# A change to a kernel

A Trainium2 kernel in raw Bass. Each change is traced through the code before it is run; then its result is given, and at the end why.

## The inputs

From the reference program:

~~~python
kernel_name = 'mk_macaron_d2_jaxref_r8_ed6a13'
~~~

The reference program's inputs, by name, type and shape:

~~~text
L0_attn_x: float32 [4, 256, 256]
L0_attn_Wq: float32 [2048, 256]
L0_attn_Wk: float32 [512, 256]
L0_attn_Wv: float32 [512, 256]
L0_attn_Wo: float32 [256, 2048]
L0_ffn_w_gate_up: float32 [2048, 256]
L0_ffn_w_down: float32 [256, 1024]
L1_attn_W_qkv: float32 [768, 256]
L1_attn_W_o: float32 [256, 256]
L1_ffn_gate_w: float32 [8, 256]
L1_ffn_w_gate: float32 [8, 256, 176]
L1_ffn_w_up: float32 [8, 256, 176]
L1_ffn_w_down: float32 [8, 176, 256]
L1_ffn_sw_gate: float32 [256, 704]
L1_ffn_sw_up: float32 [256, 704]
L1_ffn_sw_down: float32 [704, 256]
L1_ffn_shared_gate_w: float32 [256, 1]
~~~

## The kernel

This version passes the check below. Parts that the changes do not touch are left out, as marked.

~~~python
import math
from contextlib import ExitStack
import concourse.bass as bass
from concourse import mybir
P = 128
D = 256
KD = D // P
NB = 4
S = 256
TOK = NB * S
TT = TOK // P
HALF = TOK // 2
TPH = HALF // P
UPH = 2
INTER = 1024
JF = INTER // P
E, I_EXP, I_SH = 8, 176, 704
# ... lines 18 to 34 left out
RU = KV0 + H0
H1, DH1 = 16, 16
# ... lines 37 to 43 stand in the diff
SW = 2.0 ** 10
SH = 2.0 ** 5
SQ = 2.0 ** 4
SP = 2.0 ** 10
A_N, B_N, C_N, D_N = GLU + D, 4 * D, GLU, D
F32, F16, BF16, I32 = mybir.dt.float32, mybir.dt.float16, mybir.dt.bfloat16, mybir.dt.int32
ALU = mybir.AluOpType
ACT = mybir.ActivationFunctionType
AX = mybir.AxisListType
# ... lines 53 to 60 left out
def macaron(nc, x_in, wa_in, wb_in, wc_in, wd_in, wg_in, rope0_in, rope1_in, mask_in, idf_in,
            tri_in, sel_in, out):
    ds = bass.ds
    ctx = ExitStack()
    with ctx:
# ... lines 66 to 69 left out
        WA = sb("WA", [P, A_N * (JF + 1)], F32)
        WB = sb("WB", [P, B_N * (JF + 1)], F32)
# ... lines 72 to 83 left out
        X = sb("X", [P, TT, D], F32)
        XT = sb("XT", [P, 2, KD, TOK], F16)
        XN = sb("XN", [P, NB, 2, ROW], F32)
# ... lines 87 to 100 left out
        ARENA = sb("ARENA", [P, 4736], F32)
# ... lines 102 to 107 left out
        PT1 = ARENA[:, 1152:3456].bitcast(F16).rearrange("p (a s n) -> p a s n", a=6, s=2)
        ROUT = sb("ROUT", [P, 1536], F32)
# ... lines 110 to 137 left out
        MB1 = sb("MB1", [P, 2, 4], BF16)
        R1 = sb("R1", [P, 2, 4], F32)
        VB1 = WA[:, 0:TT * H1 * VC1].bitcast(F16).rearrange("p (s t h n) -> p s t h n", s=2, t=TT, h=H1)
# ... lines 141 to 148 stand in the diff
        XTB = WA[:, 5900:6412].bitcast(F16).rearrange("p (a s k t) -> p a s k t", a=2, s=2, k=KD)
        HTB = WA[0:KH, 6412:6924].bitcast(F16).rearrange("p (a s k t) -> p a s k t", a=2, s=2, k=2)
        YG = [w[:, 6928:8976].rearrange("p (u t k n) -> p u t k n", u=UPH, t=2, k=2) for w in (WA, WB)]
# ... lines 152 to 155 left out
        MASK = sb("MASK", [P, P], BF16)
        IDH = sb("IDH", [P, P], F16)
        IDB = sb("IDB", [P, P], BF16)
# ... lines 159 to 166 left out
        PS = ctx.enter_context(nc.psum_tensor("PS", [P, 8, 512], F32))
# ... lines 168 to 180 left out
        x_sum, bn_half, bn_done = sem("x_sum"), sem("bn_half"), sem("bn_done")
        var_scaled, rstd_done, xn_done = sem("var_scaled"), sem("rstd_done"), sem("xn_done")
        turned, turned_hi, turned_lo = sem("turned"), sem("turned_hi"), sem("turned_lo")
# ... lines 184 to 188 left out
        idx_done, table_done, x_part = sem("idx_done"), sem("table_done"), sem("x_part")
# ... lines 190 to 192 left out
        gathered = [sem(f"gathered{i}") for i in range(NB)]
# ... lines 194 to 206 left out
        qk1_in, v1_in, v1_hi, v1_lo = sem("qk1_in"), sem("v1_in"), sem("v1_hi"), sem("v1_lo")
        rope1_mul, rope1_sum, qk1_hi, qk1_lo = (sem(n) for n in ("rope1_mul", "rope1_sum", "qk1_hi", "qk1_lo"))
        q1_turned, k1_turned, q1_copied, k1_copied = (sem(n) for n in ("q1_turned", "k1_turned", "q1_copied", "k1_copied"))
        scores1, shift1_done, shifted1 = (sem(n) for n in ("scores1", "shift1_done", "shifted1"))
        exp1_done, pt1_hi, pt1_lo = (sem(n) for n in ("exp1_done", "pt1_hi", "pt1_lo"))
        pv1_done, recip1_done, o1_done, proj1_done = (sem(n) for n in ("pv1_done", "recip1_done", "o1_done", "proj1_done"))
        block = ctx.enter_context(nc.Block())
        def after(eng, semaphore, count):
            if not isinstance(count, int) or count > 0:
                eng.wait_ge(semaphore, count)
        TILES = [JF, JF, JS, JS]
        STEPS = [0, 2 * JF, 4 * JF, 4 * JF + 2 * JS, 4 * JF + 4 * JS]
# ... lines 219 to 231 stand in the diff
            hf = u // UPH
            if phase in GLU_OF:
                f = GLU_OF.index(phase)
                eng.wait_ge(down_done, steps_before(f, hf) + TILES[f])
            elif phase == 1:
                eng.wait_ge(proj_done, NS0 * hf + NS0 - 1 + u % UPH)
# ... lines 238 to 242 left out
            return slice(0, P // 2 if last_tile(f, j) else P)
        def weights(f):
# ... lines 245 to 251 stand in the diff
            return SIDE if (n, hf) == (6, 0) else 2 * hf
        def y_tiles(u, phase=None):
# ... lines 254 to 311 left out
        def run_glu(eng, f, hf, step, side, parts=(0, 99)):
# ... lines 313 to 335 left out
        P0, P1 = H0 // 2, H1 // 4
        N_CONST = 3
        def half_of(q, hf):
            return slice(hf * HALF, (hf + 1) * HALF)
# ... lines 340 to 359 stand in the diff
            return QT1B[0][:, pair, :] if pair < 3 else QT1B[1][:, pair - 3, :]
        def even_odd(hf):
            return KZ1[hf].rearrange("p (h e) t -> p h e t", e=2)
# ... lines 363 to 370 left out
        def _(sp):
            x3 = x_in.rearrange("b (t p) d -> p (b t) d", p=P)
            o3 = out.rearrange("b (t p) d -> p (b t) d", p=P)
            sp.dma_start(X[:, 0:TPH, :], x3[:, 0:TPH, :]).then_inc(dma_x[0], 16)
            sp.dma_start(WA[:, A_N:2 * A_N], wa_in[:, 0:A_N]).then_inc(dma_a[0], 16)
            sp.dma_start(WA[:, 2 * A_N:3 * A_N], wa_in[:, A_N:2 * A_N]).then_inc(dma_a[1], 16)
            sp.dma_start(X[:, TPH:, :], x3[:, TPH:, :]).then_inc(dma_x[1], 16)
# ... lines 378 to 380 left out
            for dst, src in ((ROPE0, rope0_in), (ROPE1, rope1_in), (TRI, tri_in)):
                sp.dma_start(dst.ap(), src).then_inc(dma_const, 16)
            sp.dma_start(WB[:, B_N:], wb_in).then_inc(dma_b[0], 16)
            sp.dma_start(WC[:, C_N:], wc_in[:, EXP_TILES * C_N:]).then_inc(dma_c, 16)
            for c, i0, n, e, at in pieces(I_EXP):
                raw = WE[:, (e + 1) * G_N:(e + 2) * G_N].rearrange("p (j n) -> p j n", j=4)
                side = wc_in[:, c * C_N:c * C_N + 2 * D].rearrange("p (j i) -> p j i", j=4)
                sp.dma_start(raw[:, :, at:at + n], side[:, :, i0:i0 + n]).then_inc(dma_g, 16)
            sp.wait_ge(rows_zero, 1)
            sp.wait_ge(base_set, 5)
            for table in XS:
                t3 = table.rearrange("(a p) d -> p a d", p=P)
                sp.dma_start(t3[:, :, 0:D + 1], ROUT[:, 0:D + 1].rearrange("p (o n) -> p o n", o=1)
                             .broadcast_to([P, ROWS // P, D + 1])).then_inc(dma_z, 16)
# ... lines 395 to 424 left out
        def _(pool):
# ... lines 426 to 432 left out
            def turn(n, hf, units=range(UPH)):
                for u in (UPH * hf + i for i in units):
                    c = norm_count(n, u)
                    pool.wait_ge(bn_done, 2 * c + 2)
                    pl.tensor_scalar(RSTD[:, u, 0, :], MV[:, u, :, 1], SX ** -2, EPS * SX ** -2,
                                     ALU.mult, ALU.add).then_inc(var_scaled, 1)
                    pool.wait_ge(var_scaled, c + 1)
                    pl.tensor_tensor(RSTD[:, u, 1, :], RSTD[:, u, 0, :], NHALF[:, :],
                                     ALU.pow).then_inc(rstd_done, 1)
# ... lines 442 to 497 left out
            def rope_sine(r, a):
                pool.wait_ge(rope_swap, 2 * r + 2)
                t2 = T2[:, a, :].rearrange("p (b t) -> p b t", b=2)
                pl.tensor_tensor(t2, t2, ROPE0[:, 1:2, :].broadcast_to([P, 2, S]), ALU.mult).then_inc(rope_sin, 1)
# ... lines 502 to 505 left out
            def step0(hf, p, x):
# ... lines 507 to 515 left out
                pl.tensor_tensor(pr, pr, rs.broadcast_to([P, 2, S]), ALU.mult).then_inc(norm_done, 1)
# ... lines 517 to 531 left out
            def rotated1(t):
                a = t % 2
                pool.wait_ge(rope1_mul, 3 * t + 3)
                pl.tensor_tensor(T1[:, a, :], T1[:, a, :], T2[:, a, :], ALU.add).then_inc(rope1_sum, 1)
            def q1_low(t):
# ... lines 537 to 579 stand in the diff
            pl.memset(ROUT[:, 0:D + 1], 0.0).then_inc(rows_zero, 1)
            pl.iota(IOT[:, :], [[1, 32]], base=0, channel_multiplier=0).then_inc(iota_done, 1)
            pl.iota(IDP[:, :], [[2 * P, ROWS // P + TT]], base=0, channel_multiplier=2).then_inc(iota_done, 1)
# ... lines 583 to 606 left out
            pool.wait_ge(x_sum, 3 * NB + UPH)
# ... lines 608 to 615 left out
        def _(act):
# ... lines 617 to 620 left out
            def split(c, raw, hi, lo, back):
# ... lines 622 to 629 stand in the diff
                                  ACT.Copy).then_inc(turned_hi, 1)
            def routing(n, hf):
                m = ROUTED.index((n, hf))
# ... lines 633 to 676 left out
            def step0(hf, p, x):
                st, r = NS0 * hf + 4 * p + x, RU * hf + KV0 + 2 * p
                more, before = not (isinstance(p, int) and p >= P0 - 1), not (isinstance(p, int) and p in (0, P0))
                if lagged(p, x, 2, P0):
                    act.wait_ge(pt_done, st - 1)
                    after(act, pv_done, st - 3)
                    bank = odd_bank(hf) + 1 if x % 2 else 6
                    sc.activation(PT0[:, x % 2, 0, :], PS[:, bank, :], ACT.Copy, scale=SP).then_inc(pt_hi, 1)
                if lagged(p, x, 0, P0):
                    act.wait_ge(shift_done, st + 1)
                    bank = odd_bank(hf) if x % 2 else 5
# ... lines 688 to 736 left out
            def values1_high(t):
                act.wait_ge(v1_in, t + 1)
                sc.activation(VB1[:, 0, t, :, 0:DH1], PS[:, v_bank(t), 0:D].rearrange("p (h n) -> p h n", n=DH1),
                              ACT.Copy, scale=SQ / (SX * SW)).then_inc(v1_hi, 1)
# ... lines 741 to 750 stand in the diff
                              ACT.Copy).then_inc(qk1_hi, 1)
            def queries1(t):
                act.wait_ge(q1_turned, t + 1)
                q = PS[:, q_bank(t), :].bitcast(F16).rearrange("p (h t) -> p h t", t=P)
                cols = ds(t % TPH * P, P)
                if t < TPH:
                    sc.activation(QT1A[:, :, cols], q, ACT.Copy).then_inc(q1_copied, 1)
                    return
                sc.activation(QT1B[0][:, :, cols], q[:, 0:3, :], ACT.Copy)
# ... lines 760 to 766 stand in the diff
                def tokens_high(b):
                    g = NBK * m + b
                    act.wait_ge(xb_turned, g + 1)
                    after(act, gu_done, g - 1)
# ... lines 771 to 792 left out
                for i in range(NBK + 2):
# ... lines 794 to 800 left out
                        tokens_high(i + 2)
# ... lines 802 to 821 stand in the diff
                    sc.activation(PT1[:, w % 6, 0, :], PS[:, bank, 0:384], ACT.Exp, bias=LNSP[:, :],
                                  scale=SC1 / SQ ** 2).then_inc(pt1_hi, 1)
# ... lines 824 to 846 stand in the diff
            split(*split_a(0))
            turn_high(0, 0)
# ... lines 849 to 876 left out
        def _(dve):
# ... lines 878 to 883 left out
            def part(ins):
                parts[0] += 1
                ins.then_inc(x_part, 1)
                return parts[0]
            def add_shared(m, u):
                y_ready(dve, 3 if m == 0 else 5, u)
                return [part(v.scalar_tensor_tensor(X[:, 2 * u + t, :], y_tiles(u)[:, t, :], SG[:, 2 * u + t:2 * u + t + 1],
                                                    X[:, 2 * u + t, :], ALU.mult, ALU.add)) for t in range(2)]
            def add_expert(u, k, t, done):
                dve.wait_ge(x_part, done)
                return v.scalar_tensor_tensor(X[:, 2 * u + t, :], YG[u // UPH][:, u % UPH, t, k, :],
# ... lines 895 to 902 stand in the diff
                        part(ins)
                ins.then_inc(x_sum, 1)
            def add_phase(phase, u):
# ... lines 906 to 909 left out
                v.scalar_tensor_tensor(X[:, 2 * u:2 * u + 2, :], y_tiles(u, phase), Y_SCALE[phase],
                                       X[:, 2 * u:2 * u + 2, :], ALU.mult, ALU.add).then_inc(x_sum, 1)
            def turn_add(n, u):
                if n:
                    add_phase(n - 1 if n < 5 else 4, u)
            def turn_variance(n, u):
                c, phase = norm_count(n, u), n - 1 if n < 5 else 4
                if n:
                    dve.wait_ge(x_sum, phase * NB + u + 1)
                else:
                    dve.wait_ge(dma_x[u // UPH], 16)
                for t in range(2):
                    v.bn_stats(BST[:, u, t, :], X[:, 2 * u + t, :]).then_inc(bn_half, 1)
                dve.wait_ge(bn_half, 2 * c + 2)
                for t in range(2):
                    v.bn_aggr(MV[:, u, t, :], BST[:, u, t, :]).then_inc(bn_done, 1)
            def turn_stats(n, hf, units=range(UPH)):
                for u in (UPH * hf + i for i in units):
                    turn_add(n, u)
                    turn_variance(n, u)
            def turn_norm(n, hf, units=range(UPH)):
                if n == 4:
                    dve.wait_ge(scattered[hf], 16 * 2 * TPH)
                for u in (UPH * hf + i for i in units):
                    dve.wait_ge(rstd_done, norm_count(n, u) + 1)
# ... lines 935 to 942 stand in the diff
                                    XT[:, 0, :, u * S:(u + 1) * S], ALU.subtract).then_inc(turned_lo, 1)
# ... lines 944 to 955 left out
            def routing_maxima(n, hf):
                l, m = RL[:, :, 0:E], RE[:, 2, :, 0:1]
                at = ROUTED.index((n, hf)) + 1
                if at == 1:
                    dve.wait_ge(dma_z, 64)
                dve.wait_ge(logits, at)
                link(v.tensor_scalar(RL[:, :, 0:GATES], PS[:, route_bank(n, hf), 0:TPH * 16].rearrange("p (t n) -> p t n", t=TPH)
                                     [:, :, 0:GATES], 1 / (SX * SW), None, ALU.mult))
                v.tensor_reduce(m, l, AX.X, ALU.max).then_inc(max_route, 1)
                dve.wait_ge(max_route, at)
# ... lines 966 to 986 left out
            def routing_slots(n, hf):
                at = ROUTED.index((n, hf)) + 1
                dve.wait_ge(prefixed, at)
                count = PS[:, route_bank(n, hf) + 1, 0:(TPH + 1) * E].rearrange("p (t e) -> p t e", e=E)
                ins = v.tensor_tensor(SLB, count[:, 0:TPH, :], K1024[:, :].rearrange("p (o e) -> p o e", o=1)
# ... lines 992 to 1214 left out
            def rotate1(t):
# ... lines 1216 to 1221 left out
                v.tensor_tensor(T1[:, a, :].rearrange("p (h n) -> p h n", n=DH1), ps.rearrange("p (h n) -> p h n", n=DH1),
                                ROPE1[:, t % 2:t % 2 + 1, 0, :].broadcast_to([P, 2 * H1, DH1]),
                                ALU.mult).then_inc(rope1_mul, 1)
                for e in range(2):
                    v.tensor_tensor(t2[:, :, :, e], p2[:, :, :, 1 - e],
                                    sn[:, :, :, e].broadcast_to([P, 2 * H1, DH1 // 2]),
                                    ALU.mult).then_inc(rope1_mul, 1)
            def values1_low(t):
                dve.wait_ge(v1_hi, t + 1)
                v.scalar_tensor_tensor(VB1[:, 1, t, :, 0:DH1],
                                       PS[:, v_bank(t), 0:D].rearrange("p (h n) -> p h n", n=DH1),
                                       SQ / (SX * SW), VB1[:, 0, t, :, 0:DH1], ALU.mult,
# ... lines 1234 to 1318 stand in the diff
            turn_stats(0, 0)
            turn_norm(0, 0)
            split(*split_a(0))
            dve.wait_ge(dma_mask, 16)
            v.tensor_copy(MASK[:, :], T3[:, 0:P]).then_inc(narrowed, 1)
# ... lines 1324 to 1333 left out
            v.tensor_scalar(K128[:, :], KB[:, 0:E], float(P), None, ALU.mult).then_inc(base_set, 1)
            v.tensor_scalar(K1024[:, :], KB[:, 0:E], float(TOK), None, ALU.mult).then_inc(base_set, 1)
# ... lines 1336 to 1364 left out
        def _(pe):
            te = nc.tensor
            def product(dst, left, right, first=True, last=True):
                for n, (a, b) in enumerate(PASSES):
# ... lines 1369 to 1378 stand in the diff
                        for k in range(KD):
                            src = O1S[:, 2 * u + t, k * P:(k + 1) * P] if n == 5 else XN[:, u, t, k * P:(k + 1) * P]
                            ins = te.transpose(PS[:, turn_bank(n, u), k * S + t * P:k * S + (t + 1) * P], src, IDF[:, :])
                    ins.then_inc(turned, 1)
# ... lines 1383 to 1385 left out
            def route_logits(n, hf):
                pe.wait_ge(turned_lo, turn_count(n, UPH * hf + 1) + 1)
# ... lines 1388 to 1395 left out
            def prefix(n, hf):
                at = ROUTED.index((n, hf)) + 1
                pe.wait_ge(sel_done, at)
                out8 = PS[:, route_bank(n, hf) + 1, 0:(TPH + 1) * E]
                mine = MSK[:, TPH * hf:TPH * hf + TPH, :]
                te.matmul(out8[:, 0:TPH * E], LOW[:, :], mine.rearrange("p t e -> p (t e)"), start=True, stop=False,
                          skip_group_check=True)
# ... lines 1403 to 1419 left out
            def glu(f, hf, tail, parts=(0, 99)):
                w, n = weights(f), GLU_TURN[f]
                tok = slice(hf * HALF, (hf + 1) * HALF)
                def step(f, hf, j, a):
                    st = steps_before(f, hf) + j
                    start = isinstance(j, int) and j == 0
                    if start:
                        pe.wait_ge(turned_lo, turn_count(n, UPH * hf + 1) + 1)
                    if (f, hf) == (0, 0):
# ... lines 1429 to 1435 stand in the diff
                        pe.wait_ge(he_done, NBK * (f - 1))
                    after(pe, gated, st if start else st - 1)
# ... lines 1438 to 1458 left out
                def side(f, hf, j):
# ... lines 1460 to 1570 left out
            def attention0(hf, n, th):
# ... lines 1572 to 1603 left out
                for x in range(4):
                    if x == 1:
                        pe.wait_ge(turned_lo, turn_count(n, UPH * th + 1) + 1)
# ... lines 1607 to 1614 left out
            def queries_keys1(t):
                for k in range(KD):
                    ins = product(PS[:, qkv_bank(t), :].rearrange("p (c n) -> p c n", c=2),
                                  lambda s: XT[:, s, k, ds(t * P, P)], lambda s: WD16[:, 3 * k:3 * k + 2, s, :],
                                  k == 0, k == KD - 1)
                ins.then_inc(qk1_in, 1)
            def values1(t):
                for k in range(KD):
                    ins = product(PS[:, v_bank(t), 0:D], lambda s: XT[:, s, k, ds(t * P, P)],
                                  lambda s: WD16[:, 3 * k + 2, s, :], k == 0, k == KD - 1)
                ins.then_inc(v1_in, 1)
# ... lines 1626 to 1686 stand in the diff
                                      lambda s: XT[:, s, k, (2 * u + t) * P:(2 * u + t + 1) * P],
                                      lambda s: WD16[:, 6 + k, s, :], k == 0, k == KD - 1)
                ins.then_inc(proj1_done, 1)
            def attention1():
                pe.wait_ge(ones_set, 2)
                wait_split(pe, W_ALL)
                pe.wait_ge(turned_lo, turn_count(4, 1) + 1)
                for t in range(2):
                    queries_keys1(t)
                    values1(t)
# ... lines 1697 to 1760 stand in the diff
            def left_down(f, hf):
# ... lines 1762 to 1815 left out
    side = lambda n, s: np.concatenate([t["L1_ffn_w_" + n].transpose(1, 0, 2).reshape(D, E * I_EXP), t["L1_ffn_sw_" + s]], axis=1)
# ... lines 1817 to 1842 left out
    for part in range(2):
# ... lines 1844 to 1860 left out
~~~

## The check

Each version is built for the chip and then run in the instruction-level simulator with its race detector on. The run must end, and the outputs must be finite and agree with the reference within bounds. A version can fail by a data race, a semaphore race, a deadlock, NaN or inf, wrong values, a read of memory that it has not written, or a refusal by the build. The simulator fills memory that was never written with NaN and refuses most reads of bytes that still belong to an earlier tile.

## Change 1, to the kernel above

~~~diff
--- before.py
+++ after.py
@@ -37,7 +37,7 @@
 SC1 = DH1 ** -0.5
 VC1 = DH1 + 1
 NG1 = H1
-UN = 2 * H1
+UNITS = 4 * H1
 BLK1 = 3
 EPS = 1e-5
 SX = 2.0 ** 6
@@ -141,8 +141,9 @@
         KZ1 = [KZ1A, WA[:, 4352:8448].bitcast(F16).rearrange("p (h t) -> p h t", t=HALF)]
         QT1B = [WA[:, 8448:9216].bitcast(F16).rearrange("p (h t) -> p h t", t=HALF),
                 ARENA[:, 3456:4736].bitcast(F16).rearrange("p (h t) -> p h t", t=HALF)]
-        QK1 = [x.bitcast(F16).rearrange("p (a h n) -> p a h n", a=2, h=2 * H1)
-               for x in (ARENA[:, 1024:3072], WB[:, 6912:8960])]
+        QK1 = [x.bitcast(F16).rearrange("p (h n) -> p h n", h=2 * H1)
+               for x in (ARENA[:, 1024:2048], ARENA[:, 2048:3072], ARENA[:, 3456:4480], ROUT[:, 0:1024],
+                         WB[:, 6928:7952], WB[:, 7952:8976], WB[:, 6928:7952], WB[:, 7952:8976])]
         O1S = WA[:, 2304:2304 + TT * D].rearrange("p (t n) -> p t n", t=TT)
         XB = WA[:, 4352:4352 + 3 * ROW].rearrange("p (i n) -> p i n", i=3)
         YB = WA[:, 5132:5900].rearrange("p (i n) -> p i n", i=3)
@@ -219,13 +220,14 @@
         GLU_TURN, GLU_OF = [0, 2, 3, 6], [0, 2, 3, 5]
         Y_SCALE = [0.5 / (SH * SW), 1.0 / (SQ * SW), 0.5 / (SH * SW), 0.5 / (SH * SW), 1.0 / (SQ * SW),
                    0.5 / (SH * SW)]
-        TURNS = [(n, h) for n in range(5) for h in range(2)] + [(5, 0), (6, 0), (5, 1), (6, 1)]
+        TURNS = [(n, u) for n in range(4) for u in range(NB)] + [(4, 0), (4, 1), (4, 2), (5, 0), (4, 3)] + \
+            [(6, 0), (5, 1), (6, 1), (5, 2), (5, 3), (6, 2), (6, 3)]
         NORMS = [t for t in TURNS if t[0] != 5]
         ROUTED = [(3, 0), (3, 1), (6, 0), (6, 1)]
         def turn_count(n, u):
-            return UPH * TURNS.index((n, u // UPH)) + u % UPH
+            return TURNS.index((n, u))
         def norm_count(n, u):
-            return UPH * NORMS.index((n, u // UPH)) + u % UPH
+            return NORMS.index((n, u))
         def steps_before(f, hf):
             return STEPS[f] + hf * TILES[f]
         def y_ready(eng, phase, u):
@@ -245,7 +247,8 @@
             return WA16 if f < 2 else WC16
         SIDE = 6
         def turn_bank(n, u):
-            return SIDE + u % UPH if n == 5 or (n == 6 and u < UPH) or (n == 4 and u >= UPH) else u
+            side = {(4, 2): 7, (4, 3): 7, (5, 0): 7, (6, 0): 7, (5, 1): 6, (6, 1): 6, (5, 2): 7, (5, 3): 6}
+            return side.get((n, u), u)
         def output_bank(u):
             return SIDE + u if u < UPH else u
         def route_bank(n, hf):
@@ -340,20 +343,28 @@
         def odd_bank(hf):
             return 2 * (1 - hf)
         def unit(w):
-            return w // UN, w % UN // 2, w % 2
+            return w // H1, w % H1
+        def scores_bank(w):
+            return w % 2
         def keys_bank(w):
             return 4 + w % 2
-        def value1_bank(g):
-            return 2 + g % 2
+        def value1_bank(w):
+            return 2 + w // 2 % 2
         def qkv_bank(t):
-            return SIDE if t >= TPH else 4 + t % 2
+            return 4 + t if t < 2 else SIDE
         def v_bank(t):
-            return SIDE + 1 if t >= TPH else t % 2
+            return t if t < 2 else (SIDE + 1, SIDE)[t % 2]
         def q_bank(t):
-            return SIDE + 1 if t >= TPH else SIDE
-        K_BANK = SIDE + 1
-        Q_AT, V_AT, TQ_AT, TK_AT = (3, 9, 15, 20), (5, 14, 20, 25), (10, 16, 22, 27), (12, 18, 24, 29)
-        OUT_AT = UN + 5
+            return (SIDE, 4)[t] if t < 2 else (SIDE + 1, SIDE)[t % 2]
+        def k_bank(t):
+            return (SIDE + 1, 5)[t] if t < 2 else SIDE + 1
+        def hosted(w, first, second):
+            b, x = w // H1, w % H1
+            if not 0 <= b < 3 or x not in (first, second):
+                return []
+            return [2 * b + 2 + (x == second)]
+        def shifts(w):
+            return MB1[:, w // 2 % 2, 2 * (w % 2):2 * (w % 2) + 2]
         def queries_of(hf, pair):
             if hf == 0:
                 return QT1A[:, pair, :]
@@ -537,43 +548,36 @@
                 a = t % 2
                 pool.wait_ge(qk1_hi, 2 * t + 1)
                 t4 = T1[:, a, :].rearrange("p (h o n) -> p h o n", o=1, n=DH1)
-                q4 = QK1[t // TPH][:, a, 0:H1, :].rearrange("p h (c s n) -> p h c s n", c=2, s=2)
+                q4 = QK1[t][:, 0:H1, :].rearrange("p h (c s n) -> p h c s n", c=2, s=2)
                 pl.tensor_tensor(q4[:, :, :, 1, :], t4[:, 0:H1].broadcast_to([P, H1, 2, DH1]),
                                  q4[:, :, :, 0, :], ALU.subtract).then_inc(qk1_lo, 1)
             def k1_low(t):
                 a = t % 2
                 pool.wait_ge(qk1_hi, 2 * t + 2)
                 t4 = T1[:, a, :].rearrange("p (h o n) -> p h o n", o=1, n=DH1)
-                k4 = QK1[t // TPH][:, a, H1:, :].rearrange("p h (s c n) -> p h s c n", c=2, s=2)
+                k4 = QK1[t][:, H1:, :].rearrange("p h (s c n) -> p h s c n", c=2, s=2)
                 pl.tensor_tensor(k4[:, :, 1, :, :], t4[:, H1:].broadcast_to([P, H1, 2, DH1]),
                                  k4[:, :, 0, :, :], ALU.subtract).then_inc(qk1_lo, 1)
             def attention1():
                 rotated1(0)
                 rotated1(1)
-                q1_low(0)
-                k1_low(0)
-                q1_low(1)
-                k1_low(1)
-                rotated1(2)
-                rotated1(3)
-                turn(4, 1, (0,))
-                q1_low(2)
-                k1_low(2)
-                turn(4, 1, (1,))
-                q1_low(3)
-                k1_low(3)
-                for w in range(2 * UN):
+                for t in range(2):
+                    q1_low(t)
+                    k1_low(t)
+                for w in range(UNITS):
                     pool.wait_ge(exp1_done, w + 1)
                     pl.tensor_tensor(PT1[:, w % 6, 1, :], PR1[:, w % 3, :], PT1[:, w % 6, 0, :],
                                      ALU.subtract).then_inc(pt1_lo, 1)
-                    if w - 3 in Q_AT:
-                        rotated1(TPH + Q_AT.index(w - 3))
-                    if w - 5 in Q_AT:
-                        q1_low(TPH + Q_AT.index(w - 5))
-                    if w - 6 in Q_AT:
-                        k1_low(TPH + Q_AT.index(w - 6))
-                    if w == OUT_AT + 6:
-                        turn(6, 0)
+                    for t in hosted(w, 2, 7):
+                        rotated1(t)
+                    for t in hosted(w, 5, 9):
+                        q1_low(t)
+                    for t in hosted(w, 6, 10):
+                        k1_low(t)
+                    if w in (8, 24):
+                        turn(4, 1, (w // 16,))
+                    if w in (29, 50):
+                        turn(6, 0, (w // 32,))
             turn(0, 0)
             split(*split_a(0))
             split(*split_a(1))
@@ -622,8 +626,8 @@
                 after(act, w_lo, c - back + 1)
                 after(act, w_lo_pool, c - back + 1)
                 sc.activation(hi, raw, ACT.Copy, scale=SW).then_inc(w_hi, 1)
-            def turn_high(n, hf):
-                for u in range(UPH * hf, UPH * hf + UPH):
+            def turn_high(n, hf, units=range(UPH)):
+                for u in (UPH * hf + i for i in units):
                     act.wait_ge(turned, turn_count(n, u) + 1)
                     sc.activation(XT[:, 0, :, u * S:(u + 1) * S],
                                   PS[:, turn_bank(n, u), :].rearrange("p (k t) -> p k t", k=KD),
@@ -741,10 +745,13 @@
             def qk1_high(t):
                 a = t % 2
                 act.wait_ge(rope1_sum, t + 1)
-                after(act, k1_turned, t - 1)
+                if t >= 6:
+                    act.wait_ge(k1_turned, t - 1)
+                if t in (4, 5):
+                    act.wait_ge(x_sum, 3 * NB + t - 1)
                 t4 = T1[:, a, :].rearrange("p (h o n) -> p h o n", o=1, n=DH1)
-                q4 = QK1[t // TPH][:, a, 0:H1, :].rearrange("p h (c s n) -> p h c s n", c=2, s=2)
-                k4 = QK1[t // TPH][:, a, H1:, :].rearrange("p h (s c n) -> p h s c n", c=2, s=2)
+                q4 = QK1[t][:, 0:H1, :].rearrange("p h (c s n) -> p h c s n", c=2, s=2)
+                k4 = QK1[t][:, H1:, :].rearrange("p h (s c n) -> p h s c n", c=2, s=2)
                 sc.activation(q4[:, :, :, 0, :], t4[:, 0:H1].broadcast_to([P, H1, 2, DH1]),
                               ACT.Copy).then_inc(qk1_hi, 1)
                 sc.activation(k4[:, :, 0, :, :], t4[:, H1:].broadcast_to([P, H1, 2, DH1]),
@@ -760,7 +767,7 @@
                 sc.activation(QT1B[1][:, :, cols], q[:, 3:, :], ACT.Copy).then_inc(q1_copied, 1)
             def keys1(t):
                 act.wait_ge(k1_copied, 2 * t + 1)
-                k = PS[P // 2:, K_BANK, :].bitcast(F16).rearrange("p (h t) -> p h t", t=P)
+                k = PS[P // 2:, k_bank(t), :].bitcast(F16).rearrange("p (h t) -> p h t", t=P)
                 sc.activation(even_odd(t // TPH)[P // 2:, :, 1, ds(t % TPH * P, P)], k,
                               ACT.Copy).then_inc(k1_copied, 1)
             def expert_blocks(m):
@@ -802,20 +809,14 @@
                     if m == 0 and 2 <= i < 18 and i % 2 == 0:
                         split(*split_d(i // 2 - 1))
             def attention1():
-                values1_high(0)
-                values1_high(1)
-                qk1_high(0)
-                qk1_high(1)
-                values1_high(2)
-                values1_high(3)
+                for t in range(2):
+                    values1_high(t)
+                for t in range(2):
+                    qk1_high(t)
                 for t in range(2):
                     queries1(t)
                     keys1(t)
-                    qk1_high(2 + t)
-                for t in range(2, TPH):
-                    queries1(t)
-                    keys1(t)
-                for w in range(2 * UN):
+                for w in range(UNITS):
                     bank = keys_bank(w)
                     act.wait_ge(shifted1, w + 1)
                     after(act, pv1_done, w - 5)
@@ -824,23 +825,20 @@
                     after(act, pt1_lo, w - 2)
                     sc.activation(PR1[:, w % 3, :], PS[:, bank, 0:384], ACT.Exp, bias=LNSP[:, :],
                                   scale=SC1 / SQ ** 2).then_inc(exp1_done, 1)
-                    if w in V_AT:
-                        values1_high(TPH + V_AT.index(w))
-                    if w - 4 in Q_AT:
-                        qk1_high(TPH + Q_AT.index(w - 4))
-                    if w in TQ_AT:
-                        queries1(TPH + TQ_AT.index(w))
-                    if w in TK_AT:
-                        keys1(TPH + TK_AT.index(w))
-                    if w == 1:
-                        turn_high(4, 1)
-                    if w == OUT_AT + 1:
-                        turn_high(5, 0)
-                    if w == OUT_AT + 11:
-                        turn_high(6, 0)
-                    if w == OUT_AT + 16:
+                    for t in hosted(w, 2, 13):
+                        values1_high(t)
+                    for t in hosted(w, 3, 8):
+                        qk1_high(t)
+                    for t in hosted(w, 7, 11):
+                        queries1(t)
+                    for t in hosted(w, 9, 12):
+                        keys1(t)
+                    for at, n, u in ((15, 4, 2), (21, 5, 0), (31, 4, 3), (36, 6, 0), (40, 5, 1), (53, 6, 1), (55, 5, 2)):
+                        if w == at:
+                            turn_high(n, u // UPH, (u % UPH,))
+                    if w == 59:
                         routing(6, 0)
-                turn_high(5, 1)
+                turn_high(5, 1, (1,))
             act.wait_ge(zeroed, 5)
             sc.activation(LNSP2[:, :], LNSP[:, :], ACT.Tanh).then_inc(table, 1)
             act.wait_ge(dma_a[0], 16)
@@ -895,8 +893,11 @@
                                               WK[:, k, 2 * u + t:2 * u + t + 1], X[:, 2 * u + t, :], ALU.mult, ALU.add)
             def combine(m, u):
                 done = add_shared(m, u) if u >= UPH else [parts[0]] * 2
+                combine_second(u, combine_first(m, u, done))
+            def combine_first(m, u, done):
                 dve.wait_ge(gathered[u], 16 * (m + 1))
-                done = [part(add_expert(u, 0, t, done[t])) for t in range(2)]
+                return [part(add_expert(u, 0, t, done[t])) for t in range(2)]
+            def combine_second(u, done):
                 for t in range(2):
                     ins = add_expert(u, 1, t, done[t])
                     if t == 0:
@@ -935,8 +936,8 @@
                     for t in range(2):
                         v.tensor_scalar(XN[:, u, t, 0:D], X[:, 2 * u + t, :], MV[:, u, t, 0:1],
                                         RSTD[:, u, 1, t:t + 1], ALU.subtract, ALU.mult).then_inc(xn_done, 1)
-            def turn_low(n, hf):
-                for u in range(UPH * hf, UPH * hf + UPH):
+            def turn_low(n, hf, units=range(UPH)):
+                for u in (UPH * hf + i for i in units):
                     dve.wait_ge(turned_hi, turn_count(n, u) + 1)
                     v.tensor_tensor(XT[:, 1, :, u * S:(u + 1) * S],
                                     PS[:, turn_bank(n, u), :].rearrange("p (k t) -> p k t", k=KD),
@@ -1234,85 +1235,75 @@
                                        ALU.subtract).then_inc(v1_lo, 1)
             def keys1(t):
                 dve.wait_ge(k1_turned, t + 1)
-                k = PS[0:P // 2, K_BANK, :].bitcast(F16).rearrange("p (h t) -> p h t", t=P)
+                k = PS[0:P // 2, k_bank(t), :].bitcast(F16).rearrange("p (h t) -> p h t", t=P)
                 v.tensor_copy(even_odd(t // TPH)[0:P // 2, :, 0, ds(t % TPH * P, P)], k).then_inc(k1_copied, 1)
             def maxima(w):
-                hf, g, i = unit(w)
                 dve.wait_ge(scores1, w + 1)
                 for qt, cols in ((0, slice(0, P)), (1, slice(P, 3 * P))):
-                    v.tensor_reduce(MB1[:, g % 2, 2 * qt + i:2 * qt + i + 1], PS[:, i, cols], AX.X, ALU.max,
+                    v.tensor_reduce(shifts(w)[:, qt:qt + 1], PS[:, scores_bank(w), cols], AX.X, ALU.max,
                                     negate=True).then_inc(shift1_done, 1)
             def normalise(n):
-                hf, g = n // NG1, n % NG1
-                o = PS[:, value1_bank(g), 0:128].rearrange("p (t n) -> p t n", t=4)
-                r1 = R1[:, g % 2, :].rearrange("p (t n) -> p t n", n=1)
+                b, g = unit(2 * n)
+                o = PS[:, value1_bank(2 * n), 0:128].rearrange("p (h t n) -> p h t n", h=2, t=2)
+                r1 = R1[:, n % 2, :].rearrange("p (h t n) -> p h t n", h=2, n=1)
                 dve.wait_ge(pv1_done, 2 * n + 2)
-                v.reciprocal(r1, o[:, :, DH1:VC1]).then_inc(recip1_done, 1)
+                v.reciprocal(r1, o[:, :, :, DH1:VC1]).then_inc(recip1_done, 1)
                 dve.wait_ge(recip1_done, n + 1)
-                v.tensor_tensor(O1S[:, TPH * hf:TPH * hf + 4, ds(g * DH1, DH1)], o[:, :, 0:DH1],
-                                r1.broadcast_to([P, 4, DH1]), ALU.mult).then_inc(o1_done, 1)
+                v.tensor_tensor(O1S[:, 2 * b:2 * b + 2, ds(g * DH1, 2 * DH1)].rearrange("p t (h n) -> p h t n", h=2),
+                                o[:, :, :, 0:DH1], r1.broadcast_to([P, 2, 2, DH1]), ALU.mult).then_inc(o1_done, 1)
             def attention1():
                 rotate1(0)
                 rotate1(1)
                 values1_low(0)
                 values1_low(1)
-                turn_stats(4, 1, (0,))
+                shared = [add_shared(0, u) for u in range(UPH, NB)]
                 dve.wait_ge(kz_zero, 12)
-                rotate1(2)
-                values1_low(2)
                 keys1(0)
-                rotate1(3)
-                values1_low(3)
                 keys1(1)
-                turn_stats(4, 1, (1,))
-                turn_norm(4, 1, (0,))
-                keys1(2)
-                turn_norm(4, 1, (1,))
-                keys1(3)
                 maxima(0)
                 maxima(1)
-                for w in range(2 * UN):
-                    if w + 2 < 2 * UN:
+                done = {}
+                for w in range(UNITS):
+                    if w + 2 < UNITS:
                         maxima(w + 2)
                     if w >= 5 and w % 2:
                         normalise((w - 5) // 2)
-                    if w - 1 in Q_AT:
-                        rotate1(TPH + Q_AT.index(w - 1))
-                    if w - 1 in V_AT:
-                        values1_low(TPH + V_AT.index(w - 1))
-                    if w in TK_AT:
-                        keys1(TPH + TK_AT.index(w))
-                    if w == 1:
-                        turn_low(4, 1)
-                    if w == OUT_AT + 1:
-                        turn_low(5, 0)
-                    if w == OUT_AT + 4:
-                        turn_stats(6, 0, (0,))
-                    if w == OUT_AT + 5:
-                        turn_add(6, 1)
-                    if w == OUT_AT + 6:
-                        turn_variance(6, 1)
-                    if w == OUT_AT + 7:
-                        turn_norm(6, 0, (0,))
-                    if w == OUT_AT + 8:
-                        turn_norm(6, 0, (1,))
-                    if w == OUT_AT + 11:
-                        turn_low(6, 0)
-                    if w == OUT_AT + 14:
+                    for t in hosted(w, 1, 5):
+                        rotate1(t)
+                    for t in hosted(w, 3, 14):
+                        values1_low(t)
+                    for t in hosted(w, 9, 12):
+                        keys1(t)
+                    if w in (2, 18):
+                        done[w] = combine_first(0, 2 + w // 16, shared[w // 16])
+                    if w in (4, 20):
+                        combine_second(2 + w // 16, done[w - 2])
+                    if w in (7, 23):
+                        turn_variance(4, 2 + w // 16)
+                    if w in (10, 26):
+                        turn_norm(4, 1, (w // 16,))
+                    for at, n, u in ((15, 4, 2), (21, 5, 0), (31, 4, 3), (36, 6, 0), (40, 5, 1), (53, 6, 1), (55, 5, 2)):
+                        if w == at:
+                            turn_low(n, u // UPH, (u % UPH,))
+                    if w in (27, 48):
+                        turn_add(6, w // 32)
+                    if w in (28, 49):
+                        turn_variance(6, w // 32)
+                    if w in (30, 51):
+                        turn_norm(6, 0, (w // 32,))
+                    if w == 57:
                         routing_maxima(6, 0)
-                    if w == OUT_AT + 15:
+                    if w == 58:
                         routing_ties(6, 0)
-                    if w == OUT_AT + 16:
+                    if w == 59:
                         routing_above(6, 0)
-                    if w == OUT_AT + 17:
+                    if w == 60:
                         routing_selected(6, 0)
-                    if w == OUT_AT + 20:
-                        routing_slots(6, 0)
-                    if w == OUT_AT + 22:
-                        routing_weights(6, 0)
-                normalise(2 * NG1 - 2)
-                normalise(2 * NG1 - 1)
-                turn_low(5, 1)
+                normalise(UNITS // 2 - 2)
+                normalise(UNITS // 2 - 1)
+                routing_slots(6, 0)
+                turn_low(5, 1, (1,))
+                routing_weights(6, 0)
             dve.wait_ge(dma_id, 16)
             v.tensor_copy(IDH[:, :], IDF[:, :]).then_inc(narrowed, 1)
             v.tensor_copy(IDB[:, :], IDF[:, :]).then_inc(narrowed, 1)
@@ -1369,10 +1360,10 @@
                     ins = te.matmul(dst, left(a), right(b), start=first and n == 0, stop=last and n == 2,
                                     skip_group_check=True)
                 return ins
-            def turn(n, hf):
-                for u in range(UPH * hf, UPH * hf + UPH):
+            def turn(n, hf, units=range(UPH)):
+                for u in (UPH * hf + i for i in units):
                     if n == 5:
-                        pe.wait_ge(o1_done, NG1 * (hf + 1))
+                        pe.wait_ge(o1_done, H1 // 2 * (u + 1))
                     else:
                         pe.wait_ge(xn_done, 2 * norm_count(n, u) + 2)
                     for t in range(2):
@@ -1429,7 +1420,7 @@
                         wait_split(pe, j + 1)
                     if (f, hf) == (2, 0) and j == 0:
                         wait_split(pe, READY_C)
-                    if f >= 2 and start and (n, hf) in ROUTED:
+                    if f >= 2 and j == (1 if (n, hf) == (6, 0) else 0) and (n, hf) in ROUTED:
                         pe.wait_ge(idx_done, ROUTED.index((n, hf)) + 1)
                     if f >= 2 and hf == 1 and j == PRE[f]:
                         pe.wait_ge(ye_copied, NBK * (f - 1))
@@ -1626,61 +1617,64 @@
             def turn_q(t):
                 pe.wait_ge(qk1_lo, 2 * t + 1)
                 for x in range(H1 // 2):
-                    src = QK1[t // TPH][:, t % 2, :, :].rearrange("p h n -> p (h n)")[:, x * P:(x + 1) * P]
+                    src = QK1[t].rearrange("p h n -> p (h n)")[:, x * P:(x + 1) * P]
                     ins = te.transpose(PS[:, q_bank(t), :].bitcast(F16)[:, x * P:(x + 1) * P], src, IDH[:, :])
                 ins.then_inc(q1_turned, 1)
             def turn_k(t):
                 pe.wait_ge(qk1_lo, 2 * t + 2)
                 for x in range(H1 // 2):
                     y = x + H1 // 2
-                    src = QK1[t // TPH][:, t % 2, :, :].rearrange("p h n -> p (h n)")[:, y * P:(y + 1) * P]
-                    ins = te.transpose(PS[:, K_BANK, :].bitcast(F16)[:, x * P:(x + 1) * P], src, IDH[:, :])
+                    src = QK1[t].rearrange("p h n -> p (h n)")[:, y * P:(y + 1) * P]
+                    ins = te.transpose(PS[:, k_bank(t), :].bitcast(F16)[:, x * P:(x + 1) * P], src, IDH[:, :])
                 ins.then_inc(k1_turned, 1)
             def diagonal(bank):
                 return PS[:, bank, 0:BLK1 * P].rearrange("p (b n) -> p b n", b=BLK1)[:, 0:BLK1:2, :]
             def twice(x):
                 return x.rearrange("p (o n) -> p o n", o=1).broadcast_to([P, 2, P])
             def scores_of(w):
-                hf, g, i = unit(w)
+                b, g = unit(w)
+                hf, at, bank = b // 2, b % 2 * S, scores_bank(w)
+                if g == 0:
+                    pe.wait_ge(q1_copied, 2 * b + 2)
+                    pe.wait_ge(k1_copied, 4 * b + 4)
                 after(pe, shift1_done, 2 * (w - 2) + 2)
                 for qt, c0 in ((0, 0), (1, P)):
-                    te.matmul(PS[:, i, c0:c0 + (qt + 1) * P], queries_of(hf, g // 2)[:, i * S + qt * P:i * S + (qt + 1) * P],
-                              KZ1[hf][:, g, i * S:i * S + (qt + 1) * P], start=qt == 0, stop=False,
-                              skip_group_check=True)
-                te.matmul(diagonal(i), IDB[:, :], twice(MASK[:, :]), start=False, stop=True,
+                    te.matmul(PS[:, bank, c0:c0 + (qt + 1) * P], queries_of(hf, g // 2)[:, at + qt * P:at + (qt + 1) * P],
+                              KZ1[hf][:, g, at:at + (qt + 1) * P], start=qt == 0, stop=False, skip_group_check=True)
+                te.matmul(diagonal(bank), IDB[:, :], twice(MASK[:, :]), start=False, stop=True,
                           skip_group_check=True).then_inc(scores1, 1)
             def turned_scores(w):
-                hf, g, i = unit(w)
-                bank = keys_bank(w)
+                b, g = unit(w)
+                hf, at, bank = b // 2, b % 2 * S, keys_bank(w)
                 after(pe, exp1_done, w - 1)
                 for kt in range(2):
-                    te.matmul(PS[:, bank, 2 * kt * P:2 * P + kt * P], KZ1[hf][:, g, i * S + kt * P:i * S + (kt + 1) * P],
-                              queries_of(hf, g // 2)[:, i * S + kt * P:(i + 1) * S], start=kt == 0, stop=False,
+                    te.matmul(PS[:, bank, 2 * kt * P:2 * P + kt * P], KZ1[hf][:, g, at + kt * P:at + (kt + 1) * P],
+                              queries_of(hf, g // 2)[:, at + kt * P:at + S], start=kt == 0, stop=False,
                               skip_group_check=True)
                 te.matmul(diagonal(bank), MASK[:, :], twice(IDB[:, :]), start=False, stop=False, skip_group_check=True)
             def shift(w):
-                hf, g, i = unit(w)
                 bank = keys_bank(w)
                 pe.wait_ge(shift1_done, 2 * w + 2)
                 for qt in range(2):
-                    ins = te.matmul(PS[:, bank, qt * P:(1 + 2 * qt) * P],
-                                    MB1[:, g % 2, 2 * qt + i:2 * qt + i + 1].broadcast_to([P, P]),
+                    ins = te.matmul(PS[:, bank, qt * P:(1 + 2 * qt) * P], shifts(w)[:, qt:qt + 1].broadcast_to([P, P]),
                                     twice(IDB[:, :]) if qt else IDB[:, :], start=False, stop=qt == 1,
                                     skip_group_check=True)
                 ins.then_inc(shifted1, 1)
             def values_of(w):
-                hf, g, i = unit(w)
+                b, g = unit(w)
+                if g == 0:
+                    pe.wait_ge(v1_lo, 2 * b + 2)
                 pe.wait_ge(pt1_lo, w + 1)
                 after(pe, o1_done, w // 2 - 1)
                 for qt in range(2):
                     for kt in range(qt + 1):
                         blk = qt + kt
-                        c0 = (2 * i + qt) * 32
-                        ins = product(PS[:, value1_bank(g), c0:c0 + VC1], lambda s: PT1[:, w % 6, s, blk * P:(blk + 1) * P],
-                                      lambda s: VB1[:, s, TPH * hf + 2 * i + kt, g, :], kt == 0, kt == qt)
+                        c0 = (2 * (w % 2) + qt) * 32
+                        ins = product(PS[:, value1_bank(w), c0:c0 + VC1], lambda s: PT1[:, w % 6, s, blk * P:(blk + 1) * P],
+                                      lambda s: VB1[:, s, 2 * b + kt, g, :], kt == 0, kt == qt)
                 ins.then_inc(pv1_done, 1)
             def output(u):
-                pe.wait_ge(turned_lo, turn_count(5, UPH * (u // UPH) + 1) + 1)
+                pe.wait_ge(turned_lo, turn_count(5, u) + 1)
                 for t in range(2):
                     for k in range(KD):
                         ins = product(y_tiles(u, 4)[:, t, :],
@@ -1697,64 +1691,71 @@
                 last_down(2, 1)
                 for t in range(2):
                     pe.wait_ge(rope1_mul, 3 * t + 3)
-                    queries_keys1(2 + t)
-                    pe.wait_ge(v1_lo, t + 1)
-                    values1(2 + t)
-                for t in range(TPH):
-                    after(pe, q1_copied, t)
                     turn_q(t)
-                    after(pe, k1_copied, 2 * t)
                     turn_k(t)
-                pe.wait_ge(v1_lo, TPH)
-                pe.wait_ge(rope1_mul, 3 * TPH)
-                pe.wait_ge(q1_copied, TPH)
-                pe.wait_ge(k1_copied, 2 * TPH)
+                pe.wait_ge(v1_lo, 2)
                 scores_of(0)
                 scores_of(1)
-                for w in range(2 * UN):
+                for w in range(UNITS):
                     turned_scores(w)
                     shift(w)
-                    if w == UN - 2:
-                        pe.wait_ge(q1_copied, TT)
-                        pe.wait_ge(k1_copied, 2 * TT)
-                    if w + 2 < 2 * UN:
+                    if w + 2 < UNITS:
                         scores_of(w + 2)
+                    if w == 3:
+                        pe.wait_ge(x_part, 2 * UPH + 2 * 3 + 2 * UPH)
                     if w >= 3:
                         values_of(w - 3)
-                    if w == 0:
-                        turn(4, 1)
-                    if w in Q_AT:
-                        t = TPH + Q_AT.index(w)
-                        pe.wait_ge(turned_lo, turn_count(4, 3) + 1)
+                    for t in hosted(w, 0, 4):
+                        pe.wait_ge(turned_lo, turn_count(4, t // 2) + 1)
+                        pe.wait_ge(q1_copied, t - t % 2)
+                        pe.wait_ge(v1_lo, t - t % 2)
                         pe.wait_ge(rope1_mul, 3 * t)
                         queries_keys1(t)
-                    if w in V_AT:
-                        t = TPH + V_AT.index(w)
+                    for t in hosted(w, 1, 13):
                         pe.wait_ge(k1_copied, 2 * t)
+                        pe.wait_ge(q1_copied, t + t % 2)
                         values1(t)
-                    if w in TQ_AT:
-                        t = TPH + TQ_AT.index(w)
-                        pe.wait_ge(v1_lo, t + 1)
+                    for t in hosted(w, 7, 11):
+                        pe.wait_ge(rope1_mul, 3 * t + 3)
+                        pe.wait_ge(v1_lo, t + 1 - t % 2)
+                        turn_q(t)
+                    for t in hosted(w, 9, 12):
+                        pe.wait_ge(q1_copied, t + 1 - t % 2)
                         pe.wait_ge(k1_copied, 2 * t)
-                        turn_q(t)
-                    if w in TK_AT:
-                        t = TPH + TK_AT.index(w)
-                        pe.wait_ge(q1_copied, t + 1)
                         turn_k(t)
-                    if w == OUT_AT:
-                        turn(5, 0)
-                    if w in (OUT_AT + 3, OUT_AT + 4):
-                        output(w - OUT_AT - 3)
-                    if w == OUT_AT + 10:
-                        turn(6, 0)
-                    if w == OUT_AT + 13:
+                    if w == 14:
+                        pe.wait_ge(k1_copied, 8)
+                        turn(4, 1, (0,))
+                    if w == 20:
+                        pe.wait_ge(v1_lo, 5)
+                        turn(5, 0, (0,))
+                    if w == 24:
+                        pe.wait_ge(rope1_mul, 18)
+                        output(0)
+                    if w == 30:
+                        pe.wait_ge(k1_copied, 12)
+                        turn(4, 1, (1,))
+                    if w == 35:
+                        pe.wait_ge(v1_lo, 7)
+                        turn(6, 0, (0,))
+                    if w == 39:
+                        pe.wait_ge(rope1_mul, 24)
+                        turn(5, 0, (1,))
+                    if w == 46:
+                        pe.wait_ge(k1_copied, 16)
+                        output(1)
+                    if w == 52:
+                        pe.wait_ge(v1_lo, 8)
+                        turn(6, 0, (1,))
+                    if w == 54:
+                        turn(5, 1, (0,))
+                    if w == 56:
                         route_logits(6, 0)
-                    if w == OUT_AT + 19:
+                    if w == UNITS - 1:
                         prefix(6, 0)
-                for w in range(2 * UN - 3, 2 * UN):
+                for w in range(UNITS - 3, UNITS):
                     values_of(w)
-                pe.wait_ge(idx_done, 3)
-                turn(5, 1)
+                turn(5, 1, (1,))
                 output(2)
                 output(3)
             nothing = (lambda: None, lambda: None)
~~~

### Trace

1. The hunks, in order.
   - Constants: `UNITS = 4 * H1` = 64 replaces `2 * UN` as the bound of the loops.
   - `QK1`: eight views instead of two, over ARENA, ROUT and WB.
   - `TURNS`, `NORMS`, `turn_count`, `norm_count`: now per (n, u).
   - `turn_bank`, `scores_bank`, `value1_bank`, `qkv_bank`, `v_bank`, `q_bank`, `k_bank`, `hosted`, `shifts`: PSUM banks 0-7 and the schedule.
   - Pool: `q1_low`, `k1_low`, `attention1`.
   - Act: `turn_high` by unit, waits in `qk1_high`, `attention1`.
   - DVE: `combine` split in two, `turn_low` by unit, `maxima`, `normalise`, `attention1`.
   - PE: `turn` by unit, an `idx_done` wait moved for (6, 0), `scores_of` through `output`, `attention1`.

2. Is the new order of turns the same on every engine? PE issues (4,2) at w=14, (5,0) at 20, (4,3) at 30, (6,0) at 35, (5,1) at 39, (6,1) at 52, (5,2) at 54, then (5,3). Act and DVE use 15, 21, 31, 36, 40, 53, 55, then the tail. `TURNS` lists exactly that order, so `turned`, `turned_hi` and `turned_lo` count correctly. `NORMS` gives (4,2), (4,3), (6,0), (6,1); Pool runs them at 8, 24, 29, 50 and DVE variances at 7, 23, 28, 49. These agree.

3. Do the `QK1` views fit and stay clear of live data? Each is 1024 fp32 columns = 2048 F16 = 32 heads × 64. ROUT has 1536 columns, and ARENA ends at 4736 against 4480. Views 0 and 1 overlap `PT1`, but exp 0 needs `shifted1`, which follows both turns on PE. View 2 overlaps `QT1B[1]`, first written by `queries1(4)` at w=23, after `turn_k(2)` at w=9. Views 4 and 5 cover `YG[1]` for u=2 and u=3; `act.wait_ge(x_sum, 3 * NB + t - 1)` asks 15 and 16, the counts set by `combine_second(2)` and `(3)`. Views 6 and 7 reuse them after `k1_turned` 5 and 6. Other users of ROUT are in left-out lines.

4. Does the added `pe.wait_ge(x_part, 2 * UPH + 2 * 3 + 2 * UPH)` count right? Shared adds for u=0,1 give 4, their combines 3 each give 10, and shared adds for u=2,3 give 14. The constant is 14, and DVE issues those adds before `keys1(0)`, so PE at w=3 is not stuck on later work.

5. Bank 6 and 7 hosting for t=2,3. At w=0 QK2 goes to bank 6 after `q1_copied` 2. At w=1 V2 goes to bank 7 after `k1_copied` 4. At w=4 QK3 goes to bank 6 after `rope1_mul` 9. At w=7 Q2 goes to bank 7 after `v1_lo` 3; at w=9 K2 follows `q1_copied` 3. At w=11 Q3 enters bank 6 after `rope1_mul` 12; at w=12 K3 enters bank 7 after `k1_copied` 6; at w=13 V3 enters bank 6 after `q1_copied` 4. `turn(4, 1, (0,))` takes bank 7 after `k1_copied` 8. Every handover has its wait.

6. The middle trip, t=4,5. At w=16 QK4 takes bank 6 after `turned_lo` for (4,2) and `v1_lo` 4. At w=17 V4 takes bank 7. At w=20 `pe.wait_ge(v1_lo, 5)` frees bank 7 and `turn(5, 0, (0,))` writes it, since `turn_bank(5, 0)` is 7. At w=23 `hosted(w, 7, 11)` gives t=4 and `turn_q(4)` writes `q_bank(4)` = `(SIDE + 1, SIDE)[0]` = bank 7. In between, Act must read bank 7 in `turn_high` for (5,0) and DVE in `turn_low`, both at w=21. What makes PE wait for those reads?

7. Direct waits before `turn_q(4)`: `rope1_mul` 15, set by `rotate1(4)` at DVE w=17; `v1_lo` 5, set at DVE w=19; `qk1_lo` 9, set by Pool `q1_low(4)` at w=21, behind `exp1_done` 22 and `qk1_hi` 9 (Act w=19). None names `turned_lo`, and `exp1_done` 22 is the increment of exp 21, which Act issues before `turn_high` in the same trip.

8. Indirect waits of PE at w=23. `turned_scores(23)` waits `exp1_done` 22, again exp 21. `shift(23)` waits `shift1_done` 48, set by `maxima(23)`, which DVE issues first thing in trip 21. `scores_of(25)` also waits 48. `values_of(20)` waits `pt1_lo` 21 and `o1_done` 9; `normalise(8)` sets 9 in DVE trip 21, still ahead of `turn_low`. All of these precede the (5,0) reads in their engines' programs. The first PE wait on `turned_lo` for (5,0) is in `output(0)` at w=24, one trip too late.

9. The left-out head of `rotate1` cannot help: both `rotate1(5)` and `rotate1(4)` are issued before `turn_low` in trip 21. So a PE write and Act/DVE reads of bank 7, all partitions, are unordered. The Trainium skill's PSUM page says two engines on one bank and quadrant are not arbitrated and collide; TensorE issue order orders only its own writes. DVE still has `normalise(8)` and `rotate1(5)` between its last signal to PE and these reads, so overlap is practical too.

10. Do the sister places have the same gap? (6,0) enters bank 7 at w=35, is read at 36, and `turn_q(6)` comes at w=39; `shift(39)` needs `maxima(39)` from DVE trip 37, after `turn_low`. (5,1) enters bank 6 at 39, is read at 40, and `turn_q(7)` at w=43 needs `maxima(43)` from trip 41. (4,2) and (4,3) are covered by `turned_lo` at w=16 and 32. Only (5,0) is short, by one trip.

11. Could a deadlock come before it? `turn(5, 0, (0,))` needs `o1_done` 8, from `normalise(7)` in DVE trip 19, which needs `pv1_done` 16 from PE w=18. QK6 at w=32 needs reads at trip 31, which need PE only up to w=31. No cycle appears in the printed lines.

12. Counts, order of turns and aliases close. The bank 7 reuse at w=23 is left unordered on every schedule, so the forecast is a data race on PSUM bank 7 between `turn_q(4)` and the reads of turn (5,0); the remaining doubt lies in left-out lines.

Verdict before the run: it fails with a data race (chance of passing: 10 in 100).

### Result

The version failed with a data race.

~~~text
PsumBankConflict: PSUM bank conflict (core 0): PE WRITE(PS) and the earlier Activation READ(PS) both use PSUM bank 7, partitions 0-31, and nothing orders them: the earlier instruction is Activation instruction #708 and engine PE is only synchronized with Activation instructions through #707.
Prior Instruction I-3436 : ACT Activation wait:S[turned]>=20 out=[dt.float16@XT_set:[[4096, 128], [1024, 2], [1, 256]]] in=[dt.float32@PS_set+3584:[[4096, 128], [1, 512]], 0, 1, 0] func=ActivationFunctionType.Copy  update:S[turned_hi]++1
Current Instruction I-12130 :  PE Matmult wait:S[qk1_lo]>=9 out=[dt.float16@PS_set+7168:[[8192, 128], [1, 128]]] in=[dt.float16@IDH_set:[[128, 128], [1, 128]], dt.float16@WB_set+13856:[[18432, 128], [1, 128]]] start_tensor_calc=True stop_tensor_calc=True is_transpose=True tile_size=(128, 128) tile_position=(0, 0) 
~~~

## Trying a fix

Steps 6 to 9 found this. PE's Matmult, waiting for `qk1_lo` 9, is `turn_q(4)` on bank 7; Activation's read waiting for `turned` 20 is `turn_high` of (5, 0). PE needs `turned_lo` 20. Likewise, `turn_q(5)` takes bank 6 before `turn_add(6, 0)` reads what `output(0)` likely left there.

~~~diff
--- before.py
+++ after.py
@@ -1719,4 +1719,8 @@
                         pe.wait_ge(rope1_mul, 3 * t + 3)
                         pe.wait_ge(v1_lo, t + 1 - t % 2)
+                        if t == 4:
+                            pe.wait_ge(turned_lo, turn_count(5, 0) + 1)
+                        if t == 5:
+                            pe.wait_ge(x_sum, 4 * NB + 1)
                         turn_q(t)
                     for t in hosted(w, 9, 12):
~~~

`turned_lo` 20 comes from DVE trip 21, behind Act's read, and needs PE only up to w=21, so w=23 can wait for it. `x_sum` 17 comes from `turn_add(6, 0)` in trip 27, which needs `scores_of(29)`, issued earlier in PE's trip 27, and `output(0)`; no cycle appears. The new risk is small; other users of ROUT and the routing banks stand in left-out lines and could hide another fault. Chance of passing: 80 in 100.

The patched version passed the check.

The pass confirms that with both waits the race of `turn_q(4)` is gone and no deadlock appears; the patched version was not run on a chip. The patch cures the fault. The `x_sum` wait, never tested alone, rests on the left-out `y_tiles`. "takes bank 6 before" says too much: the write and that read were unordered. At w=27 PE now waits for `turn_add(6, 0)` of DVE's trip 27.

## Why change 1 failed

The rule comes from the message and the Trainium skill's PSUM page: two engines on one bank and quadrant are not arbitrated, so a wait has to order the write after the last read.

Before the change `turn(5, 0)` came at w=37, after the last `turn_q` and `turn_k` of the loop, so neither could overwrite its result.

A chip could be harmed too: a collision can corrupt the read, and an early write destroys values not yet read.

The trace in hindsight. Steps 6 to 9 decided it.

Step 10, "Only (5,0) is short", is false, likely: `output(0)` goes to `output_bank(0)`, bank 6, and `shift(27)` reaches only `maxima(27)` of DVE trip 25, two trips before `turn_add(6, 0)`. The patched version waits for `x_sum` 17 there. This rests partly on the left-out `y_tiles`.

Step 9, "`normalise(8)` and `rotate1(5)` between its last signal", is false: PE waits for `normalise(8)` through `o1_done` 9, so only `rotate1(5)` lies between.

Step 3 left ROUT's other users open; the patched version keeps that view and passed.

To carry over. When PSUM banks are rescheduled between engines, find for each write into a reused bank and quadrant the wait, direct or through a chain, that covers the other engines' last access to the former contents, and compare it with the exact instruction it reaches. Include output banks as well as transpose banks; one trip short is a race.
